# A change to a kernel

A Trainium2 kernel in raw Bass. Each change is traced through the code before it is run; then its result is given, and at the end why.

## The inputs

From the reference program:

~~~python
kernel_name = 'mk_xattn_seq_d4_seqx_r4_e2b37e'
~~~

The reference program's inputs, by name, type and shape:

~~~text
x: float32 [2, 1024, 256]
ctx_1024: float32 [2, 77, 256]
itok_BxS_0_255: int32 [2, 1024]
mask_Bx1x1xS2_if1: int32 [2, 1, 1, 77]
L0_xattn_w_qkv: float32 [256, 768]
L0_xattn_b_qkv: float32 [768]
L0_xattn_w_ckv: float32 [256, 512]
L0_xattn_b_ckv: float32 [512]
L0_xattn_g1: float32 [256]
L0_xattn_be1: float32 [256]
L0_xattn_g2: float32 [256]
L0_xattn_be2: float32 [256]
L0_xattn_gf: float32 [256]
L0_xattn_bf: float32 [256]
L0_xattn_w1: float32 [256, 1024]
L0_xattn_b1: float32 [1024]
L0_xattn_w2: float32 [1024, 256]
L0_xattn_b2: float32 [256]
L1_xattn_Wq: float32 [3, 256, 256]
L1_xattn_bq: float32 [3, 256]
L1_xattn_Wk: float32 [3, 256, 256]
L1_xattn_bk: float32 [3, 256]
L1_xattn_Wv: float32 [3, 256, 256]
L1_xattn_bv: float32 [3, 256]
L1_xattn_gamma: float32 [3, 256]
L1_xattn_beta: float32 [3, 256]
L1_xattn_Wff: float32 [3, 256, 256]
L1_xattn_bff: float32 [3, 256]
L2_xattn_gamma_q: float32 [256]
L2_xattn_gamma_kv: float32 [256]
L2_xattn_Wq: float32 [256, 256]
L2_xattn_Wk: float32 [256, 256]
L2_xattn_Wv: float32 [256, 256]
L2_xattn_Wo: float32 [256, 256]
L3_xattn_wv: float32 [16, 16]
L3_xattn_wk: float32 [16, 16]
L3_xattn_wq: float32 [16, 16]
L3_xattn_w_out: float32 [256, 256]
L3_xattn_b_out: float32 [256]
L3_xattn_g1: float32 [256]
L3_xattn_beta1: float32 [256]
L3_xattn_w_ff1: float32 [256, 1024]
L3_xattn_b_ff1: float32 [1024]
L3_xattn_w_ff2: float32 [1024, 256]
L3_xattn_b_ff2: float32 [256]
L3_xattn_g2: float32 [256]
L3_xattn_beta2: float32 [256]
~~~

## The kernel

This version passes the check below. Parts that the changes do not touch are left out, as marked.

~~~python
from contextlib import ExitStack
import concourse.bass as bass
from concourse import mybir
F32 = mybir.dt.float32
F32R = mybir.dt.float32r
BF16 = mybir.dt.bfloat16
I32 = mybir.dt.int32
ALU = mybir.AluOpType
ACT = mybir.ActivationFunctionType
AX = mybir.AxisListType
ds = bass.ds
B, T, D, F, SC = 2, 1024, 256, 1024, 77
P = 128
TOK = B * T
NT = TOK // P
TB = T // P
CH = 512
# ... lines 18 to 24 left out
NCOLS = 60
MASKED = -1.0e37
NEG1 = -4294967296.0
NEG3_ROUND = -9.972771014849226e+19
LOWEST = -3.0e38
Q_RUNS = [(0, 3), (0, 2), (0, 1)]
# ... lines 31 to 37 stand in the diff
         self.out) = s
class NormSems:
    def __init__(self, s):
        self.step, self.var_ready, self.std_ready, self.scale_ready, self.normed, self.weighted, self.finished = s
class TurnSems:
    def __init__(self, s):
        self.turned, self.taken = s
class SquareSems:
    def __init__(self, s):
        self.product2, self.taken2 = s
class FeedForwardSems:
    def __init__(self, s):
        self.hid_product, self.hid_ready, self.hid_used, self.added = s
class KeyMaskSems:
    def __init__(self, s):
        self.row_ready, self.turned, self.row_cast, self.stored, self.spread = s
class ProjectSems:
    def __init__(self, s):
        self.product, self.evacuated, self.split, self.step, self.v_product, self.v_taken, self.v_ready = s[0:7]
        self.stored, self.v_stored, self.first_part = s[7:11], s[11:15], s[15]
# ... lines 58 to 67 stand in the diff
class ValueItem:
    def __init__(self, mms, p, row, g, dst):
        self.mms, self.p, self.row, self.g, self.dst = mms, p, row, g, dst
class KeyTile:
    def __init__(self, c, kind, j, diag, q0, first, last, index):
        self.c, self.kind, self.j, self.diag, self.q0 = c, kind, j, diag, q0
        self.first, self.last, self.index = first, last, index
class Attention:
# ... lines 76 to 84 stand in the diff
def build(nc, a, out):
    with ExitStack() as ctx:
        program(nc, ctx, a, out)
def program(nc, ctx, a, out):
    def sb(name, shape, dt=F32):
        return ctx.enter_context(nc.sbuf_tensor(name, shape, dt))
    def lasting(prefix, n):
        return [ctx.enter_context(nc.semaphore(f"{prefix}_{i}")) for i in range(n)]
    sets = [[ctx.enter_context(nc.semaphore(f"set{r}_{i}")) for i in range(SEMAPHORES)] for r in range(3)]
    taken = {}
    def sems(stage, kind, count):
        n = taken.get(stage, 0)
        taken[stage] = n + count
        assert taken[stage] <= SEMAPHORES
        return kind(sets[stage % 3][n:n + count])
# ... lines 100 to 102 left out
    Y = sb("y_tok", [P, NT * D])
# ... lines 104 to 132 left out
    MP = sb("neg_max_parts", [32, 3, 3, P], BF16)
    MPR = sb("neg_max_parts_r", [16, 3, 2, P], F32R)
# ... lines 135 to 144 left out
    PS = ctx.enter_context(nc.psum_tensor("banks", [P, 8, CH], F32))
# ... lines 146 to 149 left out
    PB = XT[:, :].rearrange("p (s r h n) -> p s r h n", s=2, r=2, h=2)
# ... lines 151 to 168 left out
    def need(e, sem, value):
        if not (isinstance(value, int) and value <= 0):
            e.wait_ge(sem, value)
# ... lines 172 to 179 left out
    def row(R, names, name):
        return R[:, names.index(name), :]
    ld = LoadSems(lasting("load", 11))
# ... lines 183 to 201 left out
    def load_block3(e):
# ... lines 203 to 205 left out
        e.wait_ge(ld.cleared, 1)
# ... lines 207 to 237 left out
    def ln(stage):
        return sems(stage, NormSems, 7)
# ... lines 240 to 243 left out
    def ln_vector(e, s, src, mode, eps, add=None, weighted=None):
        def statistics(c):
# ... lines 246 to 260 left out
            elif mode == "unbiased":
                e.tensor_scalar(VE[:, v], var, D / (D - 1.0), None, ALU.mult).then_inc(s.var_ready, 1)
            else:
                e.tensor_scalar(VE[:, v], var, eps, None, ALU.add).then_inc(s.var_ready, 1)
        def scales(c):
# ... lines 266 to 275 left out
            e.scalar_tensor_tensor(NB[:, v], MV[:, v, 0], -1.0, RS[:, v], ALU.mult, ALU.mult).then_inc(s.scale_ready, 1)
# ... lines 277 to 289 left out
    def ln_gpsimd(e, s, z, g, dst):
        for c in range(NC):
            e.wait_ge(s.normed, c + 1)
            e.tensor_tensor(four(dst, c), four(z, c), wide(g), ALU.mult).then_inc(s.weighted, 1)
    def ln_scalar(e, s, src, dst, mode, tn=None, cols=None):
# ... lines 295 to 307 left out
    def ctx_rms_vector(e, s, g, eps):
# ... lines 309 to 321 left out
        for b in range(B):
            e.scalar_tensor_tensor(CTXN[0:SC, b, :], CTXN[0:SC, b, :], RS[0:SC, b:b + 1], g[0:SC, :],
                                   ALU.mult, ALU.mult).then_inc(s.normed, 1)
# ... lines 325 to 327 left out
    def turn_chunk(e, s, c, src, ready=None):
# ... lines 329 to 344 left out
    def turn_tensor(e, s, src, ready=None):
# ... lines 346 to 350 left out
    def turn_square_tensor(e, tn, sq, w, src, ready=None):
# ... lines 352 to 359 left out
    def turn_ctx_tensor(e, s, src, ready=None, value=1):
# ... lines 361 to 375 left out
    VT = [SCR[:, :], OT[:, :], VS[:, 1, P:P + CH], VS[:, 1, P + CH:P + 2 * CH]]
    def part(parts, it, i, k):
# ... lines 378 to 401 left out
    def project_scalar(e, s, sections, parts):
        for is_feature, it, i in in_order(sections):
# ... lines 404 to 407 left out
            e.activation(RBUF[:, i % 2, 0:it.n], PS[:, i % 4, 0:it.n], it.func, bias=it.bias).then_inc(s.evacuated, 1)
            if i >= 4:
                e.wait_ge(s.stored[i % 4], 16 * (i // 4))
            e.activation(part(parts, it, i, 0), PS[:, i % 4, 0:it.n], it.func, bias=it.bias).then_inc(s.first_part, 1)
    def project_vector(e, s, sections, parts, relu):
# ... lines 413 to 424 left out
        def value(v, i):
# ... lines 426 to 428 left out
            dst = VT[i % 4][0:v.p, 0:hv * vw].rearrange("p (h w) -> p h w", w=vw)[:, :, 0:D // hv]
            src = PS[0:v.p, 4 + i % 4, 0:D].rearrange("p (h w) -> p h w", h=hv)
            if v.row is None:
                e.tensor_copy(dst, src).then_inc(s.v_taken, 1)
            else:
                r = v.row[0:v.p, :].rearrange("p (h w) -> p h w", h=hv)
                e.tensor_tensor(dst, src, r, ALU.add).then_inc(s.v_taken, 1)
            if relu:
                e.wait_ge(s.v_taken, i + 1)
                e.tensor_scalar(dst, dst, 0.0, None, ALU.max).then_inc(s.v_ready, 1)
        for is_feature, it, i in in_order(sections):
# ... lines 440 to 444 left out
            p1 = part(parts, it, i, 0)
            if parts == 3:
                p2, p3 = (part(parts, it, i, k) for k in (1, 2))
                step(e.tensor_tensor(r, r, p1, ALU.subtract))
                step(e.tensor_copy(p2, r))
                e.tensor_tensor(p3, r, p2, ALU.subtract).then_inc(s.split, 1)
            else:
                e.tensor_tensor(part(parts, it, i, 1), r, p1.bitcast(F32), ALU.subtract).then_inc(s.split, 1)
    def project_sync(e, s, sections, parts, relu, A):
        def stored_after(feat, val):
            for u in range(4):
                need(e, s.stored[u], 16 * ((feat + 3 - u) // 4))
            for u in range(4):
                need(e, s.v_stored[u], 16 * ((val + 3 - u) // 4))
# ... lines 459 to 464 left out
        def load(k, upto):
            if pieces[k] == 0:
                stored_after(*loads[k][2:])
                if k == 0:
                    e.wait_ge(A.s.cleared, 1)
            while pieces[k] < upto:
                loads[k][1](e, A, pieces[k])
                pieces[k] += 1
        for number, (is_feature, it, i) in enumerate(in_order(sections)):
            if is_feature:
                e.wait_ge(s.split, i + 1)
                src = P3[:, i % 4] if parts == 3 else P2[i % 4].bitcast(F32)
                e.dma_start(it.dst, src[:, :, 0:it.n]).then_inc(s.stored[i % 4], 16)
                nf += 1
            else:
                e.wait_ge(s.v_ready if relu else s.v_taken, i + 1)
                e.dma_start(it.dst, VT[i % 4][0:it.p, 0:it.g * 128].rearrange("p (g w) -> p g w", g=it.g))\
                    .then_inc(s.v_stored[i % 4], 16)
                nv += 1
            for k, x in enumerate(loads):
                if number + 1 >= x[0] and pieces[k] < LOAD_PIECES:
                    load(k, pieces[k] + 1)
        for k in range(len(loads)):
            if pieces[k] < LOAD_PIECES:
                load(k, LOAD_PIECES)
        stored_after(nf, nv)
    def project(stage):
        return sems(stage, ProjectSems, 16)
    def q_items(b, w, off, dst, bias, func, diag=False):
        its = []
        for half in range(T // CH):
            c = b * (T // CH) + half
            for m in range(KT):
# ... lines 498 to 501 left out
                its.append(FeatureItem(
                    mms=mms, n=CH, func=func, bias=0.0 if bias is None else COL[:, bias + m:bias + m + 1],
                    reverse=dst is k3_dst, dst=dst(b, m)[:, :, half * CH:(half + 1) * CH]))
        return its
    def c_items(w, off, dst, bias, func, diag=False):
        its = []
        for m in range(KT):
# ... lines 509 to 512 left out
            its.append(FeatureItem(
                mms=mms, n=B * SC, func=func, bias=0.0 if bias is None else COL[:, bias + m:bias + m + 1],
                reverse=dst is c3_dst, dst=dst(m)))
# ... lines 516 to 522 left out
    def v_items(b, w, off, rowv, dst, ngroup, tile0):
        its = []
        for t in range(b * TB, (b + 1) * TB):
            mms = [(XTF[:, k, t * P:(t + 1) * P], w[:, k, off:off + D]) for k in range(KT)]
            its.append(ValueItem(mms=[(slice(0, D), mms)], p=P, row=rowv, g=ngroup,
                                       dst=dst[b, :, :, t % TB + tile0, :].rearrange("g p w -> p g w")))
        return its
    def vc_items(w, off, rowv, dst, ngroup, diag=False):
        its = []
        for b in range(B):
            lhs = [CTXT[:, k, b * SC:(b + 1) * SC] for k in range(KT)]
            if diag:
                mms = [(slice(k * P, (k + 1) * P), [(lhs[k], w)]) for k in range(KT)]
            else:
                mms = [(slice(0, D), [(lhs[k], w[:, k, off:off + D]) for k in range(KT)])]
# ... lines 538 to 550 stand in the diff
        A.loop = self_keys and not masked
        A.ahead = 1 if self_keys else 2
        A.pairs = A.nh // 2
        A.tiles = []
# ... lines 555 to 560 stand in the diff
                                               first=i == 0, last=i == len(keys) - 1, index=len(A.tiles)))
        A.nt = len(A.tiles)
        A.nt0 = sum(t.c == 0 for t in A.tiles)
        A.steps = A.nt * A.pairs
        A.chunks = []
        if ctx_keys and not window:
            n, size = A.nh * TB, 5 if self_keys else 6
            A.chunks += [("ctx", i, min(size, n - i), 0) for i in range(0, n, size)]
        if self_keys:
            A.chunks += [("self", h, i, half) for h in range(A.nh) for i in range(TB) for half in range(2)
                         if not causal or i * P >= half * CH]
# ... lines 572 to 580 stand in the diff
            A.loads = 4
        A.first_loads = (4 if dh == 16 else 7) * (not self_keys)
        A.constants_kept = constants_kept
        return A
    def order(A, r):
        def products(dg):
            return [("A", dg, i) for i in range(len(A.chunks))]
        m = [("M", 1, 0)] * (not A.window)
        if r == -1:
            return [products(1) + m + (products(2) if A.ahead == 2 else [])]
        if r == A.n:
            return [[("C", -1, 1)] + [(w, -1, 1) for w in A.outs]]
        o = [[] for _ in range(A.nt + 1)]
        late = int(A.sums)
        if r > 0:
            o[late].append(("C", -1, 1))
        if A.ahead == 2 and r + 1 < A.n:
            o[0] += m
# ... lines 599 to 605 stand in the diff
        o[min(A.nt0 + 1, A.nt)].insert(0, ("C", 0, 0))
        o[min(A.nt0 + 2, A.nt)] += [(w, 0, 0) for w in A.outs]
        if A.ahead == 1 and r + 1 < A.n:
            o[span] = m + o[span]
        return o
    def numbered(A, i, r):
        def count(k):
            return sum(x[0] != "C" for items in A.work[k + 1] for x in items)
        first = sum(count(k) for k in range(-1, r))
        turn = sum(count(k + 1) for k in range(A.turn)) if A.loop else 0
        assert turn % 2 == 0
        n, res = 0, []
        for items in A.work[r + 1]:
            row = []
            for w, dg, k in items:
                row.append((w, dg, k, i * turn + (first + n), 6 + (first + n) % 2))
# ... lines 622 to 624 left out
    def each_step(A, e, run):
        run(0, -1)
        run(0, 0)
        if A.loop:
            with e.Fori(0, (A.n - 2) // A.turn) as i:
                for r in range(A.turn):
                    run(i, r + 1)
        else:
            for r in range(1, A.n - 1):
                run(0, r)
        run(0, A.n - 1)
        run(0, A.n)
    def loaded_value(A, i, k):
        return (i + (k // A.slots + 1)) * (16 * A.loads) + 16 * A.first_loads * (slot_of(A, k) == 0)
    def slot_of(A, k):
        return k % A.slots
# ... lines 641 to 643 left out
    def slot16(A, u):
        if A.self:
            at = u * (2048 + 2 * (P + T))
            q, k = STK1[:, at:at + 2048], STK1[:, at + 2048:at + 2048 + 2 * (P + T)]
        else:
            q, k = STK1[:, (u + 1) * 2048:(u + 2) * 2048], STK1[:, 0:2048]
        return q.bitcast(BF16).rearrange("p (h n) -> p h n", h=4), \
            k.bitcast(BF16).rearrange("p (h n) -> p h n", h=4 if A.self else 32)
    def slot64(A, u):
        if A.self:
            return [STK1[:, u * 8192 + 2048 * i:u * 8192 + 2048 * (i + 1)].rearrange("p (h n) -> p h n", h=2)
                    for i in range(4)]
        q = [STK1[:, u * 4096 + 2048 * i:u * 4096 + 2048 * (i + 1)] for i in range(2)]
        return [x.rearrange("p (h n) -> p h n", h=2) for x in q] + \
            [STK1[:, 12288 + 1024 * i:12288 + 1024 * (i + 1)].rearrange("p (h n) -> p h n", h=8) for i in range(2)]
    def head_of_k(A, g, h):
        if A.self:
            return h
        return g * A.nh + h if A.dh == 64 else (4 * (g % 2) + h) * 2 * B + g // 2 % 2 * B + g // 4
    def slot_v(A, g, u):
        return V_SLOTS[u] if A.self else VS1[:, g * P:(g + 1) * P]
    def load_group(e, A, g, u, pieces=(0, 1, 2, 3)):
        sem = A.s.loaded[u]
        if A.dh == 16:
            q, k = slot16(A, u)
            row = 0
            for piece, ((q0, q1), (k0, k1)) in enumerate(zip(Q_RUNS, K_RUNS)):
                sl = slice(row, row + 16 * (q1 - q0))
                row = sl.stop
                if piece not in pieces:
                    continue
                def rows(parts, a, b):
                    return parts[g // 2, a:b, :, 4 * (g % 2):4 * (g % 2) + 4, :].rearrange("k d h n -> (k d) h n")
                context = C3[k0:k1, :, 4 * (g % 2):4 * (g % 2) + 4, g // 2 % 2, g // 4].rearrange("k d h n -> (k d) h n")
                e.dma_start(q[sl, :, :], rows(Q3, q0, q1)).then_inc(sem, 16)
                if A.self:
                    e.dma_start(k[sl, :, P:P + T], rows(K3, k0, k1)).then_inc(sem, 16)
                    e.dma_start(k[sl, :, 0:SC], context).then_inc(sem, 16)
            if A.self and 3 in pieces:
                v = V16.rearrange("b g p t w -> (b g p) (t w)")
                e.dma_start(V_SLOTS[u][:, 128:1152], v[g * P:(g + 1) * P, 128:1152]).then_inc(sem, 16)
                e.dma_start(V_SLOTS[u][0:SC, 0:128], v[g * P:g * P + SC, 0:128]).then_inc(sem, 16)
        else:
            qa, qb, ka, kb = (x.bitcast(F32) for x in slot64(A, u))
            def rows(parts, part):
                return parts[part, g * P:(g + 1) * P, :].rearrange("(h d) n -> d h n", h=2)
            loads = [(0, qa[0:64], rows(Q2, 0)), (1, qa[64:P], rows(Q2, 1)), (2, qb[0:64], rows(Q2, 0))]
            if A.self:
                loads += [(0, ka[0:64], rows(K2, 0)), (1, ka[64:P], rows(K2, 0)), (2, kb[0:64], rows(K2, 1)),
                          (3, VS[:, u, 0:1024], V64.rearrange("b g p t w -> (b g) p (t w)")[g])]
            for piece, dst, src in loads:
                if piece in pieces:
                    e.dma_start(dst, src).then_inc(A.s.loaded[u + 2] if A.self and piece >= 2 else sem, 16)
    def load_context(e, A, piece):
        sem = A.s.loaded[0]
        if piece == 3:
            V = V16 if A.dh == 16 else V64
            e.dma_start(VS1[0:SC, 0:A.n * P].rearrange("p (g w) -> p g w", g=A.n),
                        V.rearrange("b g p t w -> p (b g) t w")[0:SC, :, 0, :]).then_inc(sem, 16)
        elif A.dh == 16:
            k = slot16(A, 0)[1]
# ... lines 705 to 708 left out
        else:
            ka, kb = (x.bitcast(F32) for x in slot64(A, 0)[2:])
            dst, part = [(ka[0:64], 0), (ka[64:P], 0), (kb[0:64], 1)][piece]
            for b in range(B):
                e.dma_start(dst[:, 4 * b:4 * b + 4, 0:SC],
                            C2[part, :, b].rearrange("(h d) n -> d h n", d=64)).then_inc(sem, 16)
    LOAD_PIECES = 4
    def load_first(e, A, piece):
# ... lines 717 to 727 stand in the diff
    def clear_slots(e, A):
        s = A.s
        if A.ctx:
            for u in range(A.slots if A.self else 1):
                fill(e, V_SLOTS[u][:, 0:P] if A.self else VS1[:, 0:A.n * P], 0.0)
        for u in range(0 if A.constants_kept else A.slots):
            if A.dh == 16:
                if A.self or u == 0:
                    k = slot16(A, u)[1]
                    fill(e, k[:, :, 0:P], 0.0)
                    fill(e, k[K16:K16 + M_ROWS, :, 0:SC], 1.0)
                if A.self:
                    fill(e, k[K16:K16 + M_ROWS, :, P:P + T], 1.0)
            else:
                qa, qb, ka, kb = (x.bitcast(F32) for x in slot64(A, u))
                fill(e, qb[64:96, :, :], 0.0)
                if A.self or u == 0:
                    if A.ctx:
                        fill(e, ka[:, :, :], 0.0)
                        fill(e, kb[0:64, :, :], 0.0)
                    fill(e, kb[64:96, :, :], 0.0)
                    fill(e, kb[64:66, :, 0:T if A.self else SC], 1.0)
# ... lines 750 to 758 stand in the diff
                if t.first:
                    if r > 0:
                        e.wait_ge(s.denominated, 2 * r + t.c - 1)
                    e.tensor_scalar(total, p, 1.0, None, ALU.mult)
                else:
                    e.tensor_tensor(total, total, p, ALU.add)
# ... lines 765 to 794 stand in the diff
            need(e, s.chunk_free, n - 1)
            if w == "A":
                v = slot_of(A, r + dg)
                if k == 0:
                    e.wait_ge(s.loaded[v], loaded_value(A, i, r + dg))
                kind, h, qt, half = A.chunks[k]
                q, keys = slot16(A, v) if A.dh == 16 else slot64(A, v)[0::2]
                rows = K16 if A.dh == 16 else P
                if kind == "ctx":
                    wide = SC if A.dh == 16 else SC + 1
                    for j in range(qt):
                        hj, tj = divmod(h + j, TB)
                        add_mask = A.masked and A.dh == 16
                        o = PS[:, bank, j * 80:j * 80 + wide]
                        m = e.matmul(o, q[0:rows, hj, tj * P:(tj + 1) * P],
                                     keys[0:rows, head_of_k(A, r + dg, hj), 0:wide], start=True, stop=not add_mask, skip_group_check=True)
# ... lines 811 to 814 left out
                else:
                    wide = min(CH, (qt + 1) * P - half * CH) if A.causal else CH
                    diag = A.causal and qt // 4 == half
                    k0 = half * CH + (P if A.dh == 16 else 0)
                    m = e.matmul(PS[:, bank, 0:wide], q[0:rows, h, qt * P:(qt + 1) * P], keys[0:rows, h, k0:k0 + wide],
                                 start=True, stop=not diag, skip_group_check=True)
                    if diag:
                        m = e.matmul(PS[:, bank, wide - P:wide], IDB[:, :], CM_S[:, :], start=False, stop=True,
                                     skip_group_check=True)
            elif w == "M":
                e.wait_ge(s.max_ready, i * A.turn + (r + dg + 1))
                m = e.transpose(PS[0:A.nh * TB, bank, 0:P], MX[:, 0:A.nh * TB], ID[:, :])
            else:
                e.wait_ge(s.copied, (i * A.turn + (r + dg)) * 2 + (k + 1))
                rows = OT[:, :] if w == "E" else OD[:, :]
                p = P if w == "E" else 64
                for j in range(4):
                    m = e.transpose(PS[:, bank, j * p:(j + 1) * p], rows[:, j * P:(j + 1) * P], ID[0:p, 0:p])
            m.then_inc(s.chunk_ready, 1)
        def scores(t, pair, i, r):
            st = t.index * A.pairs + pair
            need(e, s.gated if A.window else s.p_ready, (i * A.turn + r) * A.steps + (st - 1))
            for hh in range(2):
                h, bank = 2 * pair + hh, 2 * (st % 2) + hh
                o = PS[:, bank, 0:CH - t.q0]
                qs = slice(t.c * CH + t.q0, (t.c + 1) * CH)
                if A.dh == 16:
                    q, k = slot16(A, slot_of(A, r))
                    rows = K16 + M_ROWS * (not A.window)
# ... lines 844 to 846 left out
                    if t.diag:
                        m = e.matmul(PS[:, bank, 0:P], IDB[:, :], CM_T[:, :], start=False, stop=True, skip_group_check=True)
                else:
                    qa, qb, ka, kb = slot64(A, slot_of(A, r))
# ... lines 851 to 855 left out
        def with_v(t, part, i, r):
            if part == 0:
                e.wait_ge(s.p_ready, (i * A.turn + r) * A.steps + (t.index + 1) * A.pairs)
                if t.first:
                    need(e, s.copied, (i * A.turn + r - 1) * 2 + (t.c + 1) if A.dh == 16 else (i * A.turn + r) * 2 + t.c)
            bank = 4 + t.c if A.dh == 16 else 4
            w = P // A.nh
            vt = t.j + (1 if t.kind == "self" and A.dh == 16 else 0)
            V = slot_v(A, r, slot_of(A, r))[:, vt * P:(vt + 1) * P].rearrange("p (h w) -> p h w", h=A.nh)
            for h in range(part * A.pairs, (part + 1) * A.pairs):
                m = e.matmul(PS[w * h:w * (h + 1), bank, t.q0:CH], V[:, h, :],
                             PB[:, t.index % 2, h // 2, h % 2, 0:CH - t.q0], start=t.first, stop=t.last,
                             skip_group_check=True)
                if A.dh == 64 and A.ctx:
                    m = e.matmul(PS[32 * h:32 * (h + 1), 5, :], ONESC[:, :], PB[:, t.index % 2, 0, h, :],
                                 start=t.first, stop=t.last, skip_group_check=True)
            if part == 1:
                m.then_inc(s.pv_tile, 1)
        def denominators(g, c):
            e.wait_ge(s.summed, 2 * g + c + 1)
            need(e, s.copied, 2 * g + c)
            for h in range(2):
                m = e.matmul(PS[32 * h:32 * (h + 1), 5, :], ONES[:, :], PSUMS[:, c, h, :], start=True, stop=True,
                             skip_group_check=True)
            m.then_inc(s.denominated, 1)
        def run(i, r):
            work = numbered(A, i, r)
            if A.window and 0 <= r < A.n:
                e.wait_ge(s.loaded[slot_of(A, r)], loaded_value(A, i, r))
            if r == A.n and A.sums:
                denominators(r - 1, 1)
            if r in (-1, A.n):
                for x in work[0]:
                    if x[0] != "C":
                        chunk(*x, i, r)
                return
# ... lines 892 to 898 stand in the diff
                pieces = []
                if idx < A.nt:
                    pieces += [(scores, A.tiles[idx], k) for k in range(A.pairs)]
                if idx > 0:
                    pieces += [(with_v, A.tiles[idx - 1], k) for k in range(2)]
                chunks = [x for x in work[idx] if x[0] != "C"]
                done = 0
                for k, (piece, t, part) in enumerate(pieces):
                    piece(t, part, i, r)
                    upto = (k + 1) * len(chunks) // len(pieces)
                    for x in chunks[done:upto]:
                        chunk(*x, i, r)
                    done = upto
        each_step(A, e, run)
    def attention_scalar(e, A):
        s = A.s
        def run(i, r):
            if r in (-1, A.n):
                return
            g = i * A.turn + r
            for t in A.tiles:
                for pair in range(A.pairs):
                    st = t.index * A.pairs + pair
                    e.wait_ge(s.gated if A.window else s.s_ready, g * A.steps + (st + 1))
                    need(e, s.pv_tile, g * A.nt + (t.index - 1))
                    if A.sums:
                        need(e, s.tile_summed, g * A.nt + (t.index - 1))
                    dst = PB[:, t.index % 2, pair, :, 0:CH - t.q0]
                    if A.window:
                        e.activation(dst, dst, ACT.Square, scale=A.scale).then_inc(s.p_ready, 1)
                    else:
                        bias = 0.0
                        if A.masked:
                            b = g // (A.n // B)
                            col = b if t.kind == "ctx" else b * TB + t.j
                            bias = KB[:, col:col + 1]
                        e.activation(dst, PS[:, 2 * (st % 2):2 * (st % 2) + 2, 0:CH - t.q0], ACT.Exp, scale=A.scale,
                                     bias=bias).then_inc(s.p_ready, 1)
        each_step(A, e, run)
    def attention_vector(e, A):
# ... lines 939 to 943 left out
        def gate(t, r, g):
            st = t.index * A.pairs + r
            e.wait_ge(s.s_ready, g * A.steps + (st + 1))
            need(e, s.pv_tile, g * A.nt + (t.index - 1))
            win = MB[:, ds(g // (A.n // B) * T + t.c * CH, CH)].unsqueeze(1).broadcast_to([P, 2, CH])
            e.scalar_tensor_tensor(PB[:, t.index % 2, r, :, :], PS[:, 2 * (st % 2):2 * (st % 2) + 2, :], 0.0, win,
                                   ALU.max, ALU.mult).then_inc(s.gated, 1)
        def part_of_max(i, n, bank, g):
            kind, h, qt, half = A.chunks[i]
            if A.masked and A.dh == 64:
                need(e, s.chunk_free, n - 1)
            scratch = (SCR[:, :], WA[:, 5248:5248 + CH])[i % 2]
            if kind == "ctx":
                src = PS[:, bank, 0:qt * 80].rearrange("p (j n) -> p j n", j=qt)[:, :, 0:SC]
                if A.masked and A.dh == 64:
                    m = MB[:, ds(g // (A.n // B) * SC, SC)].unsqueeze(1).broadcast_to([P, qt, SC])
                    tmp = scratch[:, 0:qt * SC].rearrange("p (j n) -> p j n", j=qt)
                    e.tensor_tensor(tmp, src, m, ALU.add)
                    e.drain()
                    src = tmp
                e.tensor_reduce(maxf[:, h:h + qt, 2], src, AX.X, ALU.max).then_inc(s.chunk_free, 1)
            elif A.masked:
                k0 = g // (A.n // B) * T + half * CH
                e.tensor_tensor_reduce(scratch, PS[:, bank, :], MB[:, k0:k0 + CH], 1.0, LOWEST, ALU.add, ALU.max,
                                       maxp[:, h, qt, half:half + 1]).then_inc(s.chunk_free, 1)
            else:
                wide = min(CH, (qt + 1) * P - half * CH)
                e.tensor_reduce(maxp[:, h, qt, half:half + 1], PS[:, bank, 0:wide], AX.X, ALU.max).then_inc(s.chunk_free, 1)
            if i == len(A.chunks) - 1:
                e.drain()
                e.tensor_reduce(MX[:, 0:A.nh * TB].rearrange("p (h t) -> p h t", h=A.nh), maxp, AX.X, ALU.max)\
                    .then_inc(s.max_ready, 1)
# ... lines 976 to 997 stand in the diff
                e.tensor_scalar(rc, den, 1e-6, None, ALU.max)
                e.drain()
                den = rc
            r = e.reciprocal(rc, den)
            if A.query_mask:
                t0 = g // (A.n // B) * TB + 4 * c
                e.drain()
                r = e.tensor_tensor(rc, rc, QM[:, t0:t0 + 4].unsqueeze(2).broadcast_to([P, 4, A.nh]), ALU.mult)
            return r
        def output(w, n, bank, g, c):
            if w == "D":
                den = PS[:, bank, 0:256].rearrange("p (j h w) -> p j h w", j=4, h=2)[:, :, :, 0]
                reciprocal(den, g, c).then_inc(s.chunk_free, 1)
                return
            o = PS[:, bank, :].rearrange("p (j h w) -> p j h w", j=4, h=A.nh)
            if A.dh == 16:
# ... lines 1014 to 1017 left out
            dst = Y[:, :].rearrange("p (b c j g w) -> p b c j g w", b=B, c=2, j=4, g=per)[
                :, ds(b, 1), c, :, ds(g % per, 1), :].rearrange("p o j q (h w) -> p (o j q) h w", h=A.nh)
            rc = RC[:, 0:4 * A.nh].rearrange("p (j h) -> p j h", j=4).unsqueeze(3).broadcast_to([P, 4, A.nh, A.dh])
            e.tensor_tensor(dst, o[:, :, :, 0:A.dh], rc, ALU.mult).then_inc(s.chunk_free, 1)
        def run(i, r):
            g = i * A.turn + r
            for idx, items in enumerate(numbered(A, i, r)):
                if A.window and r not in (-1, A.n) and idx < A.nt:
                    for pair in range(A.pairs):
                        gate(A.tiles[idx], pair, g)
                for w, dg, k, n, bank in items:
                    if w == "C":
                        last = A.nt0 if k == 0 else A.nt
                        e.wait_ge(s.pv_tile, (g + dg) * A.nt + last)
                        if A.sums:
                            e.wait_ge(s.denominated, 2 * (g + dg) + k + 1)
                        if A.dh == 64:
                            e.tensor_copy(OD[:, :], PS[0:64, 5, :])
                        e.tensor_copy(OT[:, :], PS[:, 4 + k if A.dh == 16 else 4, :]).then_inc(s.copied, 1)
                        continue
                    e.wait_ge(s.chunk_ready, n + 1)
                    if w == "A":
                        part_of_max(k, n, bank, g + dg)
                    elif w == "M":
                        split_max((r + dg) % 3, bank)
                    else:
                        output(w, n, bank, g + dg, k)
        each_step(A, e, run)
    HID = Y[:, :].rearrange("p (m n) -> p m n", m=F // P)
    MT_F = F // P
    def ffn_tensor(e, s, w1, w2):
        def hidden(i):
            c, m = divmod(i, MT_F)
            need(e, s.hid_ready, i - 3)
            for k in range(KT):
                mm = e.matmul(PS[:, i % 4, :], w1[:, k, m * P:(m + 1) * P], XTF[:, k, c * CH:(c + 1) * CH],
                              start=k == 0, stop=k == KT - 1)
            mm.then_inc(s.hid_product, 1)
        def second(i):
            c, m = divmod(i, MT_F)
            e.wait_ge(s.hid_ready, i + 1)
            if m == 0:
                need(e, s.added, 2 * (c - 1))
            for t in range(4):
                mm = e.matmul(PS[:, 4 + 2 * (c % 2) + t // 2, t % 2 * D:(t % 2 + 1) * D], HID[:, m, t * P:(t + 1) * P],
# ... lines 1063 to 1070 left out
    def ffn_scalar(e, s, func, col):
        for i in range(NC * MT_F):
            e.wait_ge(s.hid_product, i + 1)
            need(e, s.hid_used, i - 7)
            m = i % MT_F
            e.activation(HID[:, m, :], PS[:, i % 4, :], func, bias=COL[:, col + m:col + m + 1]).then_inc(s.hid_ready, 1)
# ... lines 1077 to 1079 left out
    def ffn_vector(e, s, b2):
        add_row(e, b2)
        for c in range(NC):
            e.wait_ge(s.hid_used, (c + 1) * MT_F)
            for k in range(2):
                x = X[:, 4 * c + 2 * k:4 * c + 2 * k + 2, :]
                e.tensor_tensor(x, x, PS[:, 4 + 2 * (c % 2) + k, :].rearrange("p (t d) -> p t d", t=2), ALU.add)\
                    .then_inc(s.added, 1)
    def square_tensor(e, s, w, pairs_of_tiles):
        for j in pairs_of_tiles:
            need(e, s.taken2, j - 3)
            for t in range(2):
                for k in range(KT):
                    tt = 2 * j + t
                    m = e.matmul(PS[:, j % 4, t * D:(t + 1) * D], XTF[:, k, tt * P:(tt + 1) * P], w[:, k, :],
                                 start=k == 0, stop=k == KT - 1, skip_group_check=True)
            m.then_inc(s.product2, 1)
    def square_vector(e, s, bias=None, leaky=None):
        if bias is not None:
            add_row(e, bias)
        for j in range(NT // 2):
            e.wait_ge(s.product2, j + 1)
            o = PS[:, j % 4, :].rearrange("p (t d) -> p t d", t=2)
# ... lines 1103 to 1105 left out
            else:
# ... lines 1107 to 1110 left out
                e.scalar_tensor_tensor(z, y, 0.2, y, ALU.mult, ALU.max)
                e.drain()
                e.tensor_tensor(x, x, z, ALU.add)
    def key_masks_vector(e, layer):
# ... lines 1115 to 1123 left out
        else:
            e.tensor_scalar(KZ[:, :], KSUM[:, :], 0.0, None, ALU.is_equal)
            e.drain()
            e.tensor_scalar(KB[:, :], KZ[:, :], NEG1, None, ALU.mult)
    turn = lambda n: sems(n, TurnSems, 2)
    sq = lambda n: sems(n, SquareSems, 2)
    ff = lambda n: sems(n, FeedForwardSems, 4)
    mk = lambda n: sems(n, KeyMaskSems, 5)
    L = [6 + 4 * l for l in range(3)]
    at0 = attention(3, 16, 8, ctx_keys=True, self_keys=True, causal=True, scale=0.25)
# ... lines 1134 to 1136 left out
    at2 = attention(20, 16, 8, ctx_keys=True, window=True, scale=0.25)
    at3 = attention(24, 16, 8, ctx_keys=True, scale=0.0625, masked=True)
    p0, p1, p2, p3 = project(2), [project(l + 1) for l in L], project(19), project(23)
# ... lines 1140 to 1143 left out
    tn0, tn0c, tn0f = turn(1), turn(1), turn(4)
    tn1, tn1f, m1 = [turn(l) for l in L], [turn(l + 3) for l in L], [mk(l) for l in L]
    tn2, tn2c, tn2o = turn(18), turn(18), turn(21)
    tn3, tn3c, tn3o, tn3f = turn(22), turn(22), turn(25), turn(26)
# ... lines 1148 to 1169 left out
    r3 = lambda n: RA[:, ROWS_L3.index(n), :]
# ... lines 1171 to 1174 left out
    def _(e):
# ... lines 1176 to 1179 left out
        project_sync(e, p0, sections0, 3, False, at0)
        nxt()
        attention_sync(e, at0)
# ... lines 1183 to 1186 left out
        for l in range(3):
# ... lines 1188 to 1204 left out
            project_sync(e, p1[l], sections1[l], 2, True, at1[l])
# ... lines 1206 to 1214 left out
        project_sync(e, p2, sections2, 3, False, at2)
        nxt()
        attention_sync(e, at2)
# ... lines 1218 to 1222 left out
        project_sync(e, p3, sections3, 3, False, at3)
        nxt()
        attention_sync(e, at3)
# ... lines 1226 to 1233 left out
        e.wait_ge(ld.out, 16 * NC)
    @block.gpsimd
    def _(e):
        nxt = lambda: next_stage(e, "gpsimd")
        load_pool(e)
        nxt()
# ... lines 1240 to 1246 stand in the diff
        nxt()
        e.memset(WA[:, 4608:4992], 0.0).then_inc(ld.cleared, 1)
        for l in range(3):
            nxt()
            clear_slots(e, at1[l])
            nxt()
            attention_gpsimd(e, at1[l])
            nxt()
            ln_gpsimd(e, ln1[l], Y3, row(RB, ROWS_L1, f"gamma{l}"), X)
            nxt()
# ... lines 1257 to 1268 stand in the diff
        nxt()
        nxt()
        ln_gpsimd(e, ln3o, Y3, r3("g2"), X)
    @block.tensor
    def _(e):
        nxt = lambda: next_stage(e, "tensor")
# ... lines 1275 to 1280 left out
        attention_tensor(e, at0)
# ... lines 1282 to 1286 left out
        for l in range(3):
# ... lines 1288 to 1290 left out
            e.transpose(PS[0:n, 0, 0:p], KZ[0:p, 0:n], ID[0:p, 0:p]).then_inc(m1[l].turned, 1)
            nxt()
            project_tensor(e, p1[l], sections1[l])
# ... lines 1294 to 1301 left out
        project_tensor(e, p2, sections2)
        nxt()
        attention_tensor(e, at2)
# ... lines 1305 to 1310 left out
        project_tensor(e, p3, sections3)
        nxt()
        attention_tensor(e, at3)
# ... lines 1314 to 1321 left out
    def _(e):
# ... lines 1323 to 1329 left out
        attention_scalar(e, at0)
# ... lines 1331 to 1336 left out
        for l in range(3):
# ... lines 1338 to 1340 left out
            e.activation(KZB[0:n, 0:p], PS[0:n, 0, 0:p], ACT.Copy, scale=NEG1 * 8).then_inc(m1[l].row_cast, 1)
            nxt()
            project_scalar(e, p1[l], sections1[l], 2)
# ... lines 1344 to 1352 left out
        project_scalar(e, p2, sections2, 3)
        nxt()
        attention_scalar(e, at2)
# ... lines 1356 to 1361 left out
        project_scalar(e, p3, sections3, 3)
        nxt()
        attention_scalar(e, at3)
# ... lines 1365 to 1373 left out
    def _(e):
# ... lines 1375 to 1380 left out
        attention_vector(e, at0)
# ... lines 1382 to 1471 left out
~~~

## The check

Each version is built for the chip and then run in the instruction-level simulator with its race detector on. The run must end, and the outputs must be finite and agree with the reference within bounds. A version can fail by a data race, a semaphore race, a deadlock, NaN or inf, wrong values, a read of memory that it has not written, or a refusal by the build. The simulator fills memory that was never written with NaN and refuses most reads of bytes that still belong to an earlier tile. The race detector takes semaphore waits and drains, with what follows from them, as order. Queue order serves between TensorE's matmuls and transposes, except in the row-tile case below; on another engine it does not order a compute instruction's write after an earlier compute instruction's read, whatever the distance. It also counts as data races, when nothing orders them, two engines on one PSUM bank and 32-partition quadrant, reads included; two matmuls from different row tiles of one tiling mode into one bank and quadrant; and two Pool instructions in which different Q7 cores both read or both write the same 16 partitions, the cores being counted from each operand's start partition. A wait on an engine's compute instruction covers its earlier compute instructions. Most reads of SBUF or PSUM bytes last written under another tensor's name are refused, padding included.

## Change 1, to the kernel above

~~~diff
--- before.py
+++ after.py
@@ -31,7 +31,7 @@
 K_RUNS = [(0, 3), (1, 3), (2, 3)]
 K16 = 96
 M_ROWS = 3
-SEMAPHORES = 21
+SEMAPHORES = 23
 class LoadSems:
     def __init__(self, s):
         (self.x, self.w0, self.w1a, self.w1b, self.w1c, self.w2, self.w3, self.ctx, self.masks, self.cleared,
@@ -58,10 +58,9 @@
 class AttentionSems:
     def __init__(self, s):
         (self.s_ready, self.p_ready, self.gated, self.pv_tile, self.copied, self.chunk_ready, self.chunk_free,
-         self.max_ready, self.max_split, self.cleared, self.sending) = s[0:11]
-        self.loaded = s[11:18]
-        if len(s) > 18:
-            self.summed, self.denominated, self.tile_summed = s[18:21]
+         self.max_ready, self.max_split, self.cleared, self.summed, self.denominated, self.tile_summed) = s[0:13]
+        self.loaded = s[13:20]
+        self.rows_sent = s[20:23]
 class FeatureItem:
     def __init__(self, mms, n, func, bias, reverse, dst):
         self.mms, self.n, self.func, self.bias, self.reverse, self.dst = mms, n, func, bias, reverse, dst
@@ -76,9 +75,6 @@
     def __init__(self, dh, n, ctx, self_keys, causal, window, scale, masked, query_mask):
         self.dh, self.n, self.ctx, self.self, self.causal = dh, n, ctx, self_keys, causal
         self.window, self.scale, self.masked, self.query_mask = window, scale, masked, query_mask
-class MaxRows:
-    def __init__(self, sems):
-        self.total, self.sems = [0] * len(sems), sems
 class Weights:
     def __init__(self, qkv=None, ckv=None, w1=None, w2=None, out=None, bd=None):
         self.qkv, self.ckv, self.w1, self.w2, self.out, self.bd = qkv, ckv, w1, w2, out, bd
@@ -538,13 +534,12 @@
             its.append(ValueItem(mms=mms, p=SC, row=rowv, g=ngroup,
                                        dst=dst[b, :, 0:SC, 0, :].rearrange("g p w -> p g w")))
         return its
-    m_rows = MaxRows(lasting("max_rows_slot", 3))
     def attention(stage, dh, groups, ctx_keys=False, self_keys=False, causal=False, window=False, scale=1.0,
                   masked=False, query_mask=False, constants_kept=False):
         A = Attention(dh=dh, n=groups, ctx=ctx_keys, self_keys=self_keys, causal=causal, window=window, scale=scale,
                             masked=masked, query_mask=query_mask)
         A.sums = dh == 64 and self_keys
-        A.s = sems(stage, AttentionSems, 21)
+        A.s = sems(stage, AttentionSems, 23)
         A.nh = 4 if dh == 16 else 2
         A.slots = (3 if self_keys else 7) if dh == 16 else (2 if self_keys else 3)
         A.turn = 3
@@ -555,6 +550,7 @@
         for c in range(2):
             n_self = 0 if not self_keys else 4 * (c + 1) if causal else TB
             keys = [("ctx", 0)] * ctx_keys + [("self", j) for j in range(n_self)]
+            keys.sort(key=lambda x: (x[0] == "self") + (x[0] == "self" and not (causal and x[1] >= 4 * c)))
             for i, (kind, j) in enumerate(keys):
                 diag = causal and kind == "self" and j >= 4 * c
                 A.tiles.append(KeyTile(c=c, kind=kind, j=j, diag=diag, q0=P * (j - 4 * c) if diag else 0,
@@ -572,9 +568,6 @@
         A.outs = ("E",) if dh == 16 else ("D", "E")
         A.parts = 3 if dh == 16 else 2
         A.work = [order(A, r) for r in range(-1, A.n + 1)]
-        A.rows_before = list(m_rows.total)
-        for g in range(0 if window else groups):
-            m_rows.total[g % 3] += 16 * A.parts
         q_loads, kv_loads = (3, 4 * (ctx_keys + self_keys)) if dh == 16 else (3, 4)
         A.loads = q_loads + kv_loads * self_keys
         if dh == 64 and self_keys:
@@ -599,7 +592,7 @@
         if r > 0:
             o[1 + late] += [(w, -1, 1) for w in A.outs]
         start = 3 if A.self and A.dh == 64 else 0
-        span = A.nt + 1 if A.ahead == 2 else A.nt - 4 if A.dh == 16 else A.nt - 2
+        span = A.nt + 1 if A.ahead == 2 else A.nt - 2 if A.dh == 16 else A.nt - 2
         if r + A.ahead < A.n:
             for x in products(A.ahead):
                 o[start + x[2] * (span - start) // len(A.chunks)].append(x)
@@ -717,11 +710,34 @@
         load_group(e, A, 0, 0, (piece,))
     def attention_sync(e, A):
         s = A.s
-        for g in range(1, A.n):
-            if A.self and g == 2:
-                e.wait_ge(m_rows.sems[0], 16 * A.parts + A.rows_before[0])
-            need(e, s.pv_tile, (g - A.slots + 1) * A.nt)
-            load_group(e, A, g, slot_of(A, g))
+        def load(g):
+            if g < A.n:
+                need(e, s.pv_tile, (g - A.slots + 1) * A.nt)
+                load_group(e, A, g, slot_of(A, g))
+        def send_rows(g):
+            u = slot_of(A, g)
+            e.wait_ge(s.loaded[u], loaded_value(A, 0, g))
+            if A.self and A.dh == 64:
+                e.wait_ge(s.loaded[u + 2], (g // A.slots + 1) * 48)
+            e.wait_ge(s.max_split, g + 1)
+            for part in range(A.parts):
+                if A.dh == 16:
+                    dst, src = slot16(A, u)[0][K16 + part:K16 + part + 1], MP[0:32, g % 3, part, :]
+                else:
+                    dst, src = slot64(A, u)[1][64 + part:65 + part].bitcast(F32), MPR[0:16, g % 3, part, :].bitcast(F32)
+                e.dma_start(dst.rearrange("o h (t n) -> o (h t) n", n=P), src).then_inc(s.rows_sent[g % 3], 16)
+        first = 1 if A.self else 2
+        lead = A.slots - 1 if A.self else 3
+        for g in range(1, first + 1):
+            load(g)
+        if not A.window:
+            send_rows(0)
+        for g in range(first + 1, lead + 1):
+            load(g)
+        for g in range(A.n - 1):
+            if not A.window:
+                send_rows(g + 1)
+            load(g + lead + 1)
     def fill(e, where, value):
         e.memset(where, value)
         e.drain()
@@ -750,9 +766,7 @@
         e.drain().then_inc(s.cleared, 1)
     def attention_gpsimd(e, A):
         s = A.s
-        if A.window:
-            return
-        def sum_tiles(r):
+        for r in range(A.n if A.sums else 0):
             for t in A.tiles:
                 e.wait_ge(s.p_ready, r * A.steps + t.index + 1)
                 p, total = PB[:, t.index % 2, 0, :, :], PSUMS[:, t.c, :, :]
@@ -765,30 +779,6 @@
                 e.drain().then_inc(s.tile_summed, 1)
                 if t.last:
                     e.sem_inc(s.summed, 1)
-                if t.index == A.nt - 3:
-                    send(0, r)
-        def run(i, r):
-            if A.sums and 0 <= r < A.n:
-                sum_tiles(r)
-            elif r < A.n:
-                send(i, r)
-        def send(i, r):
-            k = r + 1
-            if k >= A.n:
-                return
-            u = slot_of(A, k)
-            e.wait_ge(s.loaded[u], loaded_value(A, i, k))
-            if A.self and A.dh == 64:
-                e.wait_ge(s.loaded[u + 2], (k // A.slots + 1) * 48)
-            e.wait_ge(s.max_split, i * A.turn + (k + 1))
-            e.sem_inc(s.sending, 1)
-            for part in range(A.parts):
-                if A.dh == 16:
-                    dst, src = slot16(A, u)[0][K16 + part:K16 + part + 1], MP[0:32, k % 3, part, :]
-                else:
-                    dst, src = slot64(A, u)[1][64 + part:65 + part].bitcast(F32), MPR[0:16, k % 3, part, :].bitcast(F32)
-                e.dma_start(dst.rearrange("o h (t n) -> o (h t) n", n=P), src).then_inc(m_rows.sems[k % 3], 16)
-        each_step(A, e, run)
     def attention_tensor(e, A):
         s = A.s
         def chunk(w, dg, k, n, bank, i, r):
@@ -892,7 +882,7 @@
             if A.self and A.dh == 64:
                 e.wait_ge(s.loaded[slot_of(A, r) + 2], (r // A.slots + 1) * 48)
             if not A.window:
-                e.wait_ge(m_rows.sems[r % 3], (i + (r // 3 + 1)) * (16 * A.parts) + A.rows_before[r % 3])
+                e.wait_ge(s.rows_sent[r % 3], (i + (r // 3 + 1)) * (16 * A.parts))
             for idx in range(A.nt + 1):
                 if A.sums and (idx == A.nt0 + 1 or (idx == 1 and r > 0)):
                     denominators(r - (idx == 1), int(idx == 1))
@@ -976,22 +966,19 @@
         def split_max(v, bank):
             w = A.nh * TB
             mt = MT[0:w, :]
+            p1 = MP[0:w, v, 0, :] if A.dh == 16 else MPR[0:w, v, 0, :]
+            e.tensor_scalar(p1, PS[0:w, bank, 0:P], -1.0, None, ALU.mult)
             e.tensor_scalar(mt, PS[0:w, bank, 0:P], -1.0, None, ALU.mult).then_inc(s.chunk_free, 1)
             e.drain()
             if A.dh == 16:
-                p1, p2, p3 = (MP[0:w, v, k, :] for k in range(3))
-                e.tensor_copy(p1, mt)
-                e.drain()
+                p2, p3 = (MP[0:w, v, k, :] for k in (1, 2))
                 e.tensor_tensor(mt, mt, p1, ALU.subtract)
                 e.drain()
                 e.tensor_copy(p2, mt)
                 e.drain()
                 e.tensor_tensor(p3, mt, p2, ALU.subtract).then_inc(s.max_split, 1)
             else:
-                hi, lo = MPR[0:w, v, 0, :], MPR[0:w, v, 1, :]
-                e.tensor_copy(hi, mt)
-                e.drain()
-                e.tensor_tensor(lo, mt, hi.bitcast(F32), ALU.subtract).then_inc(s.max_split, 1)
+                e.tensor_tensor(MPR[0:w, v, 1, :], mt, p1.bitcast(F32), ALU.subtract).then_inc(s.max_split, 1)
         def reciprocal(den, g, c):
             rc = RC[:, 0:4 * A.nh].rearrange("p (j h) -> p j h", j=4)
             if A.window:
@@ -1240,7 +1227,6 @@
         nxt()
         clear_slots(e, at0)
         nxt()
-        attention_gpsimd(e, at0)
         nxt()
         ln_gpsimd(e, ln02, Y3, row(RA, ROWS_L0, "g2"), Y3)
         nxt()
@@ -1257,12 +1243,10 @@
         nxt()
         clear_slots(e, at2)
         nxt()
-        attention_gpsimd(e, at2)
         for _ in range(3):
             nxt()
         clear_slots(e, at3)
         nxt()
-        attention_gpsimd(e, at3)
         nxt()
         nxt()
         ln_gpsimd(e, ln3, Y3, r3("g1"), X)
~~~

### Trace

1. Hunks in order.
- `SEMAPHORES` goes from 21 to 23. `AttentionSems` loses `sending`, gains `rows_sent` (3), and its indices shift.
- `MaxRows`, `m_rows` and `rows_before` go.
- `keys.sort` reorders the tiles. `span` for dh 16 with `ahead` 1 goes from nt-4 to nt-2.
- `attention_sync` now issues both the group loads and the row DMAs (MP/MPR to slot rows 96.. or 64..).
- `attention_gpsimd` keeps only the tile sums. PE waits on `rows_sent`.
- `split_max` writes p1 straight from PSUM. The calls for at0, at2 and at3 go.

2. Semaphore layout. `s[0:13]` unpacks 13 names, `loaded` is 13..19, `rows_sent` is 20..22, so 23 in all. `sems(stage, AttentionSems, 23)` meets `assert taken[stage] <= SEMAPHORES` only if nothing else is in the stage; 21 of 21 was already full, so each attention is alone. The sets grow by 6 and the lasting ones shrink by 3, which is net +3: 69 + 11 plus a few, against the 256 on the core, of which some are reserved. Printed lines show no waiter on `sending`; left-out lines cannot be checked.

3. Tile order. The key gives ctx 0, causal diagonal tiles 1, all other self tiles 2. For at0, c=0 stays ctx, 0..3. For c=1 it becomes ctx, 4, 5, 6, 7, 0, 1, 2, 3. Could a narrow tile come first with `start=t.first`? No: ctx is first with q0=0, so all 512 columns of the quadrant are started before j=5 (q0=128) accumulates. The last tile is j=3 at full width. `vt = t.j + 1`, `diag` and `q0` all derive from j, not from position. `scores`, exp and `with_v` all use `CH - t.q0`, so stale columns of PB are not read. Without causality every self tile has key 2, and the stable sort keeps their order. Only the summation order changes.

4. `span`. For at0, nt = 5 + 9 = 14 and nt0 = 5. Chunks: 32 ctx in fives gives 7, and self gives 4*(8+4)=48, so 55. The last product sits at 54*12//55 = 11, and M goes at the head of `o[12]`. M therefore follows every product it needs. C is at 6 and outs at 7. The item count is unchanged, so `turn % 2 == 0` holds and `numbered` gives PE and Vector the same order.

5. Deadlock, at0 (slots 3, first 1, lead 2). Sync: load 1, send 0, load 2, send 1, load 3, send 2, load 4, and so on.
- PE at r=-1 does the group 0 products and M; `max_split` reaches 1, so send 0 can go.
- PE at r=0 waits `rows_sent[0]` >= 48, then does products of group 1 (load 1 is issued before send 0) and M for 1. Send 1 waits `max_split` >= 2, met in r=0.
- Load 3 waits `pv_tile` >= 14, met at the end of r=0; it does not block send 1, which precedes it.
- Middle: at r=3, group 4 products need load 4, issued after send 2 and pv 28, both past.
- Last: send 7 needs M made in r=6 and load 7, which needs pv 5*14. Closed.

6. Deadlock, at3 (slots 7, `ahead` 2, first 2, lead 3). Load 1, load 2, send 0, load 3, send 1, load 4 and on. PE at r=-1 needs groups 0 and 1; at r=0 products of group 2 need load 2, which is issued before send 0. At r=1 group 3 is loaded before send 1. Load 7 comes after send 4 and needs pv of group 0. Nothing circular. at2 sends nothing and its loads stay in order.

7. Deadlock, dh 64 (slots 2, lead 1). Load 1, send 0, send 1, load 2 (pv nt). M for group 1 is in r=0, and group 2 products are in r=1, after pv nt. The second wait, `(g // A.slots + 1) * 48` on `loaded[u + 2]`, is the old expression with k=g.

8. `rows_sent` counts. PE waits `(i + r//3 + 1) * 16*parts`. In at0's loop r=3, i=1 is group 6: 3*48=144, and slot 0 has had sends 0, 3, 6. Group 7 at i=0: 3*48 on slot 1 after 1, 4, 7. Can send g+3 add to the count while PE still waits for g? Send g+3 waits `max_split` >= g+4, whose M is issued in r=g+2, after PE met g's wait. So no two groups share a slot semaphore in flight, which is the case the Trainium skill's DMA page warns of. The last three groups' counts are all waited, so none is pending at stage end.

9. Removed ordering: gpsimd used to issue the sends after its own fills. For dh 64 `fill(e, qb[64:96, :, :], 0.0)` touches rows 64 and 65, which the sends write. Is Sync ordered after it? `project_sync` has `e.wait_ge(A.s.cleared, 1)` before its first load, and `cleared` hangs on a drain after the fills. Ordered.

10. Slot reuse. Row 96.. of slot 0 in at0 is read by `scores` of group 0 and rewritten by send 3. Sync waited pv 14 in `load(3)` and then the load itself, and a wait on a PE instruction covers earlier ones. The old wait for rows 0 before load 2 is replaced by send 0's `max_split` >= 1 ahead of it; load 2 writes slot 2, and send 0 reads MP and writes slot 0, so they are disjoint.

11. `split_max`. Two reads of the PSUM bank come first; `chunk_free` is on the second and covers the first. The drain stands before `mt` and p1 are read. Does writing `mt` race with the previous split's final read of it? Previous split, `max_split`, send, `rows_sent[r]`, PE wait, M, `chunk_ready`, Vector: ordered for both `ahead` values. MP[v] p1 from three groups back is ordered the same way, its DMA read included. bf16(-x) equals the copy of fp32 -x. Outputs are in SBUF, so PSUM's 4-byte write rule does not apply, and there is one PSUM input.

12. Row DMA on Sync: no cast (bf16 to bf16, or both sides as F32), no accumulate, so it is legal for HWDGE. Its descriptors are few. Access patterns are the old ones.

13. gpsimd sums. The body runs r = 0..n-1 as before with `denominated` at `2*r + t.c - 1`, and `summed` stays after the drain. For at0, at2 and at3 the `nxt()` counts are unchanged. `next_stage` is left out.

14. Weighing. No fault follows from the printed lines. The riskiest new access is Sync's row DMA into the query slot, closed by `A.s.cleared` and by `need(e, s.pv_tile, ...)` with the `loaded` wait. What remains is the unseen clearing of the enlarged sets. The forecast is that it passes.

Verdict before the run: it passes the check (chance of passing: 86 in 100).

### Result

The version passed the check.

## Why change 1 passed

A near version deadlocked:

~~~text
DeadlockException: Deadlock detected!
simulate(): machine quiescent with 16 timeline(s) still parked — deadlock:
  Core 0: ACT waits for PE, PE waits for ACT.
  The program has branches, so an instruction said to be still to come may never run.
  Core 0: ACT is stuck at I-9798 (EventSemaphore, just before kernel.py:925): set0_0 (Sem100) is 29 and must be >= 30. PE I-2900 (Matmult, kernel.py:835) adds 1 on each pass of its loop, and PE is stuck in that loop at I-2909; 271 more instructions would add to it.
[cut]
~~~

From that version to this one:

~~~diff
--- before.py
+++ after.py
@@ -733,5 +733,5 @@
         if not A.window:
             send_rows(0)
-        for g in range(first + 1, lead + (not A.self)):
+        for g in range(first + 1, lead + 1):
             load(g)
         for g in range(A.n - 1):
~~~

The rule comes from the code: the new in-order list in `attention_sync` must issue the load of every group from 1 on ahead of the send and the PE product that wait on it. The fragile place is the seam between `for g in range(first + 1, lead + 1)` and the steady `load(g + lead + 1)`.

For at0, `first` is 1 and `lead` is 2. The passing range gives group 2, and the steady loop starts at group 3. The near version's `lead + (not A.self)` is 2, so `range(2, 2)` is empty and group 2 is never loaded.

At r=1, idx 0, PE issues one `scores` piece and then two of the five group 2 chunks placed in `o[0]`. The first of these waits on `s.loaded[2]`. A group of at0 has 14 tiles of 2 pairs, 28 steps, so `s_ready` stops at 28 + 1 = 29. ACT needs 30, exactly as the message says for `set0_0`, and r=1 is the first body of the PE loop that it names. Sync would also park in `send_rows(2)` on the same load.

The message does not print the wait at I-2909, so `loaded[2]` is likely. Its "PE waits for ACT" is not explained by `p_ready`: the next `scores` needs 28, which ACT has passed.

With group 2 loaded, `send_rows(1)` still precedes `load(3)` and its `pv_tile` wait of 14.

On a chip. No chip run of this version is shown, and a pass in the simulator leaves that open.

The trace in hindsight. The forecast was right. Step 5 decided it: it listed load 1, send 0, load 2, send 1, load 3 for at0, with load 3 waiting for `pv_tile` 14 behind send 1. That is the seam the near version broke. 

Step 14 named the row DMA into the query slot as the riskiest access; the near run points instead to the load list of step 5. Step 7 covered only two slots for dh 64; the three-slot form without self keys was not traced. Steps 2, 13 and 14 left the `sending` waiters, `next_stage` and the clearing of the larger sets to left-out lines. The pass settles these for this program in the simulator.

To carry over. When loads and sends on one queue are rewritten as a prologue plus a steady loop, list the group numbers for each slot count and check that none is skipped at the seam and that each load precedes its first waiter.
